# A change to a kernel

A Trainium2 kernel in raw Bass. Each change is traced through the code before it is run; then its result is given, and at the end why.

## The inputs

From the reference program:

~~~python
kernel_name = 'mk_xattn_seq_d4_seqx_r4_0c6d8c'
~~~

The reference program's inputs, by name, type and shape:

~~~text
x: float32 [2, 1024, 256]
ctx_1024: float32 [2, 77, 256]
mask_1xS2_bf0: bool [1, 77]
L0_xattn_norm1_scale: float32 [256]
L0_xattn_norm2_scale: float32 [256]
L0_xattn_Wq: float32 [256, 256]
L0_xattn_bq: float32 [256]
L0_xattn_Wk: float32 [256, 256]
L0_xattn_bk: float32 [256]
L0_xattn_Wv: float32 [256, 256]
L0_xattn_bv: float32 [256]
L0_xattn_Wz: float32 [256, 256]
L0_xattn_bz: float32 [256]
L0_xattn_Wgz: float32 [256, 256]
L0_xattn_bgz: float32 [256]
L0_xattn_Wgh: float32 [256, 256]
L0_xattn_bgh: float32 [256]
L0_xattn_Wg1: float32 [256, 64]
L0_xattn_bg1: float32 [64]
L0_xattn_Wg2: float32 [64, 256]
L0_xattn_bg2: float32 [256]
L0_xattn_Wgc1: float32 [256, 64]
L0_xattn_bgc1: float32 [64]
L0_xattn_Wgc2: float32 [64, 256]
L0_xattn_bgc2: float32 [256]
L0_xattn_Awq: float32 [256, 256]
L0_xattn_abq: float32 [256]
L0_xattn_Awk: float32 [256, 256]
L0_xattn_abk: float32 [256]
L0_xattn_Awv: float32 [256, 256]
L0_xattn_abv: float32 [256]
L0_xattn_Awo: float32 [256, 256]
L0_xattn_abo: float32 [256]
L0_xattn_Wf1: float32 [256, 1024]
L0_xattn_bf1: float32 [1024]
L0_xattn_Wf2: float32 [1024, 256]
L0_xattn_bf2: float32 [256]
L1_xattn_norm1_w: float32 [256]
L1_xattn_norm1_b: float32 [256]
L1_xattn_norm2_w: float32 [256]
L1_xattn_norm2_b: float32 [256]
L1_xattn_norm3_w: float32 [256]
L1_xattn_norm3_b: float32 [256]
L1_xattn_gamma1: float32 [256]
L1_xattn_gamma2: float32 [256]
L1_xattn_fc1_w: float32 [4, 256]
L1_xattn_fc1_b: float32 [4]
L1_xattn_fc2_w: float32 [256, 4]
L1_xattn_fc2_b: float32 [256]
L2_xattn_Wq: float32 [256, 256]
L2_xattn_bq: float32 [256]
L2_xattn_Wk: float32 [256, 256]
L2_xattn_bk: float32 [256]
L2_xattn_Wv: float32 [256, 256]
L2_xattn_bv: float32 [256]
L2_xattn_Wo: float32 [256, 256]
L2_xattn_ln_gamma: float32 [256]
L2_xattn_ln_beta: float32 [256]
L3_xattn_m_norm_w: float32 [256]
L3_xattn_in_proj_w: float32 [256, 1288]
L3_xattn_conv_w: float32 [768, 4]
L3_xattn_conv_b: float32 [768]
L3_xattn_dt_bias: float32 [8]
L3_xattn_A_log: float32 [8]
L3_xattn_D_skip: float32 [8]
L3_xattn_gnorm_w: float32 [512]
L3_xattn_out_proj_w: float32 [512, 256]
L3_xattn_ca_ln_w: float32 [256]
L3_xattn_ca_ln_b: float32 [256]
L3_xattn_Wq: float32 [256, 256]
L3_xattn_Wk: float32 [256, 256]
L3_xattn_Wv: float32 [256, 256]
L3_xattn_Wo: float32 [256, 256]
~~~

## The kernel

This version passes the check below. Parts that the changes do not touch are left out, as marked.

~~~python
from contextlib import ExitStack
import numpy as np
import concourse.bass as bass
from concourse import mybir
F32 = mybir.dt.float32
BF16 = mybir.dt.bfloat16
I32 = mybir.dt.int32
U8 = mybir.dt.uint8
ALU = mybir.AluOpType
ACT = mybir.ActivationFunctionType
AX = mybir.AxisListType
P = 128
B, S, D, M = 2, 1024, 256, 77
DC = D // P
T = 512
J = S // T
SUB = T // P
SLOTS = 8
ROWC = -(-SLOTS * M // P)
HALF = 4 * M
DI, DS, HM, PD = 512, 128, 8, 64
XBC = (DI + 2 * DS) // P
TAPS = 4
SWEEPS_BF, SWEEPS_F = 2, 3
FALLBACK_TEST = ALU.is_lt
TOL = 2.0 ** -20
def layout():
    vec, at = {}, 0
# ... lines 29 to 51 left out
CONST = {"ident": (0, 128), "mean": (128, 256), "last": (256, 384),
         "future": (396, 524), "ones": (524, 652), "eps6": (652, 653), "eps5": (653, 654), "neg": (660, 661), "sel": (661, 665), "half": (665, 667), "head": (667, 675), "row": (675, 678), "same": (678, 806), "copy": (806, 934)}
NCONST = 934
# ... lines 55 to 57 left out
    def put(name, v):
        c[:, CONST[name][0]:CONST[name][1]] = v
# ... lines 60 to 79 left out
def xattn_stack_kernel(nc, xT, ctxT, mask, maskc, vecs, m0, m1, m2, rows6, consts, outT):
    vcol, nvec, mats, sizes = layout()
    with ExitStack() as ctx:
        def sb(name, shape, dt=F32):
            return ctx.enter_context(nc.sbuf_tensor(name, shape, dt))
        sems = {}
        SHARED = (
# ... lines 87 to 103 left out
            (("p1", 16), ("g7_mm0", 8)),
            (("rep_mm", 8), ("g7_mm1", 8)),
            (("mn", 16), ("s70", 8)),
            (("us", 4), ("s71", 8)),
            (("ys", 4), ("yr0", 8)),
            (("p2", 32), ("yr1", 8)),
# ... lines 110 to 114 left out
            (("p2e", 32), ("iev1", 10 * J)),
            (("o6_mm", 4 * B), ("dm_mm0", 8)),
# ... lines 117 to 127 left out
        before, home = {}, {}
# ... lines 129 to 133 left out
        STARTED = {"vector": ("opg", "x1", "x3", "y", "xh")}
# ... lines 135 to 137 left out
        def begin(eng, engine):
            for name in STARTED[engine]:
                eng.sem_inc(sem(name), 1)
        def sem(name):
            name = home.get(name, name)
            if name not in sems:
                sems[name] = ctx.enter_context(nc.semaphore(name))
            return sems[name]
        def after(name, n):
            return sem(name), n + before.get(name, 0)
        X = sb("X", [P, DC, B, S])
        CX = sb("CX", [P, DC, B * M])
        CN = sb("CN", [P, NCONST])
        VC = sb("VC", [P, nvec])
        WA = sb("WA", [P, sizes[0]])
        WB = sb("WB", [P, sizes[2]])
        KB = sb("KB", [P, B * S])
        VB = sb("VB", [P, B * 12 * P])
        KF = sb("KF", [P, 2, 2, B, M])
        VS = sb("VS", [M, 2, B, D])
        CB = sb("CB", [P, 32])
        MX = sb("MX", [P, B, 2, SLOTS])
        IR = sb("IR", [P, B * J, SUB])
        RS = sb("RS", [P, B, 2, SLOTS])
        ARENA = 26640
        AR = sb("AR", [P, ARENA])
        ps = ctx.enter_context(nc.psum_tensor("ps", [P, 8, 512], F32))
        def cn(name, rows=P):
            return CN[0:rows, CONST[name][0]:CONST[name][1]]
        def v(name, k=0):
            return VC[:, vcol[name][0] + k:vcol[name][0] + k + 1]
        def w(name, chunks):
            which, lo, hi = mats[name]
            return (WA, WA, WB)[which][:, lo:hi].rearrange("p (c n) -> p c n", c=chunks)
        class Carver:
            def __init__(self, at=0):
                self.at = at
            def take(self, *shape, parts=P):
                n = int(np.prod(shape))
                a = AR[0:parts, self.at:self.at + n]
                self.at += n
                assert self.at <= ARENA, self.at
                if len(shape) == 1:
                    return a
                names = "abcdef"[:len(shape)]
                pat = "p (" + " ".join(names) + ") -> p " + " ".join(names)
                return a.rearrange(pat, **{k: s for k, s in zip(names[:-1], shape[:-1])})
        c1 = Carver()
        XN = c1.take(DC, B, S)
        H = c1.take(DC, B, J, T + 1)
        lower = c1.at
        Z = c1.take(DC, B, S)
        ZG = c1.take(DC, B, S)
        OPG = c1.take(DC, B, S)
        sweeps_at = c1.at
        UG = [[c1.take(T) for _ in range(DC)] for _ in range(B)]
        GZ = [[c1.take(T) for _ in range(DC)] for _ in range(B)]
        AA = [[c1.take(T) for _ in range(DC)] for _ in range(B)]
        HB = VB[:, 0:DC * B * J * (T + 2) // 2].bitcast(BF16).rearrange(
            "p (c b j s) -> p c b j s", c=DC, b=B, j=J)
        WGB = KB[:, 0:DC * D // 2].bitcast(BF16).rearrange(
            "p (c n) -> p c n", c=DC)
        OKC = sb("OKC", [P, 8])
        TOT = sb("TOT", [1, 4])
        FLAG = sb("FLAG", [1, 4], I32)
        UX = sb("UX", [P, 4, DC, B])
        c1b = Carver(sweeps_at)
        SQ = [c1b.take(DC, T) for _ in range(B)]
        RT = [c1b.take(T) for _ in range(B)]
        GG = [c1b.take(T) for _ in range(B)]
        UNITS = range(B * J)
# ... lines 209 to 211 left out
        GB = [c1c.take(DC, T) for _ in range(B)]
        assert c1c.at <= lower
        c3 = Carver(lower)
        QS = [c3.take(DC, T) for _ in range(B)]
        PX = [c3.take(8 * T + 256) for _ in range(B)]
        PT = [a[:, 0:6 * T].rearrange("p (k t) -> p k t", k=6) for a in PX]
        ST = [c3.take(DC, T) for _ in range(B)]
        PF = [[a[:, 6 * T + k * ROWC * P:6 * T + (k + 1) * ROWC * P] for k in range(2)] for a in PX]
        PTX = [a[0:M, 0:8 * T].rearrange("m (s r t) -> m s r t", s=2, r=4) for a in PX]
        MXP = [VB[:, b * 1024:b * 1024 + T].rearrange("p (s n) -> p s n", s=SUB) for b in range(B)]
        MXT = [VB[:, b * 1024 + T:b * 1024 + 2 * T] for b in range(B)]
        PR = [[PF[b][k][:, 0:SLOTS * M].rearrange("p (h m) -> p h m", h=SLOTS) for k in range(2)] for b in range(B)]
        XC = [c3.take(DC, T) for _ in range(B)]
        RTB = [c3.take(T) for _ in range(B)]
        FH = [[QS[b][:, k, :] if k < 2 else PT[b][:, k - 2, :] for k in range(8)] for b in range(B)]
        KEPT = sb("KEPT", [P, DC * B * M + 2 * D + 2 * P + B * 32])
        NXS = KEPT[:, 0:DC * B * M].rearrange("p (c n) -> p c n", c=DC)
        ECA, ECB = (KEPT[:, DC * B * M + k * D:DC * B * M + (k + 1) * D] for k in range(2))
        G6, GS = (KEPT[:, DC * B * M + 2 * D + k * P:DC * B * M + 2 * D + (k + 1) * P] for k in range(2))
        NF = KEPT[0:M, DC * B * M + 2 * D + 2 * P:].rearrange("m (b n) -> m b n", b=B)
        c4 = Carver(DC * B * S)
        R6 = c4.take(5, D)
        CXC = c4.take(DC, B * M)
        CSQ = c4.take(DC, B * M)
        CRT = c4.take(B * M)
# ... lines 237 to 243 left out
        U5 = c4r.take(T)
        WU = c4r.take(T)
        VR = c4r.take(T)
        U6 = c4r.take(T)
        UTK = c4r.take(SUB, P)
        USR = c4r.take(B, S)
        YSR = c4r.take(B, S)
        MN = c4r.take(B, SUB * J)
        assert c4r.at <= lower
        PE1 = [PX[k // 4][:, (k % 4) * T:(k % 4 + 1) * T] for k in range(8)]
        O6 = [[PX[b][:, (4 + h) * T:(5 + h) * T] for h in range(2)] for b in range(B)]
        RD = [[XC[b][:, h, :] for h in range(2)] for b in range(B)]
        MX4 = VB[:, 0:J * SUB * P].rearrange("p (t n) -> p t n", n=P)
# ... lines 257 to 260 left out
        XBW = XBC * (T + TAPS - 1)
        xb = [c7.take(XBW) for _ in range(B)]
        XB = [a.rearrange("p (c n) -> p c n", c=XBC) for a in xb]
        CV = [c7.take(XBC, T) for _ in range(B)]
        ZF = [c7.take(4, T) for _ in range(B)]
        ef = [c7.take(4 * T) for _ in range(B)]
        EF = [a.rearrange("p (c t) -> p c t", c=4) for a in ef]
        XN3 = [c7.take(DC, T) for _ in range(B)] + [KB[:, k * DC * T:(k + 1) * DC * T].rearrange("p (c t) -> p c t", c=DC) for k in range(B)]
        STATE = [c7.take(DI) for _ in range(B)]
        RN = [c7.take(T) for _ in range(B)]
        BT = [c7.take(P) for _ in range(B)]
        HIST = [c7.take(XBC, TAPS - 1) for _ in range(B)]
        IDB = c7.take(P // 2).bitcast(BF16)
        FUTB = c7.take(P // 2).bitcast(BF16)
# ... lines 275 to 277 left out
        DM = [xb[b][:, 0:1024].rearrange("p (h n) -> p h n", h=HM) for b in range(B)]
        DTX, WX, SE, YT = ([xb[b][:, k:k + 512] for b in range(B)] for k in (1024, 1536, 2048, 2560))
        LAM, ETR, DTR, LR = (ef[0][:, k * T:(k + 1) * T] for k in range(4))
        WR, RR = (ef[1][:, k * T:(k + 1) * T] for k in range(2))
        PARTL = [ef[1][:, 2 * T + k * T // 2:2 * T + (k + 1) * T // 2].bitcast(BF16) for k in range(3)]
        DTM, WM, EEN = (VB[:, k * T:(k + 1) * T].rearrange("p (s n) -> p s n", s=SUB) for k in range(3))
        LP = [VB[:, 3 * T + q * T // 2:3 * T + (q + 1) * T // 2].bitcast(BF16) for q in UNITS]
        D8 = VB[:, 5 * T:6 * T].bitcast(BF16).rearrange("p (h n) -> p h n", h=HM)
        TOT6 = sb("TOT6", [P, 2])
        MKU = sb("MKU", [P, -(-M // 4)], I32)
        MKC = sb("MKC", [P, 1], I32)
        ONE2 = sb("ONE2", [M, 2, 32])
        ONEP = {p: (CN[0:M, CONST["ones"][0]:CONST["ones"][0] + 32],) for p in ("a0", "a3")}
        ONEP["a2"] = (ONE2[:, 0, :], ONE2[:, 1, :])
        KEEP = sb("KEEP", [P, M])
        NEG3 = sb("NEG3", [P, HALF], BF16)
        ONESB = sb("ONESB", [P, P], BF16)
        class Chain:
            PER = 160
            def __init__(self, eng, name):
                self.eng, self.sem, self.base, self.n, self.j = eng, sem(name), 0, 0, 0
            def link(self, ins):
                self.n += 1
                ins.then_inc(self.sem, 1)
                self.eng.wait_ge(self.sem, self.j * self.PER + (self.base + self.n))
            def enter(self, j):
                self.base += self.n
                self.n, self.j = 0, j
            def turn(self):
                assert self.n < self.PER, self.n
                self.eng.sem_inc(self.sem, self.PER - self.n)
            def leave(self, trips):
                self.base += self.PER * trips
                self.n, self.j = 0, 0
        def mm(out, lhsT, rhs, first=True, last=True):
            return nc.tensor.matmul(out, lhsT, rhs, start=first, stop=last)
        def nk(j, per, k):
            return j * per + (k + 1)
        def n2(j, b):
            return nk(j, B, b)
        def tj(j):
            return bass.ds(j * T, T)
        def feat(w_, c, mo):
            return w_[:, c, mo * P:(mo + 1) * P]
        def bc(a, n, axis):
            a = a.unsqueeze(axis)
            shape = list(a.shape)
            shape[axis] = n
            return a.broadcast_to(shape)
        def bank(b, k):
            return ps[:, 4 * b + k, :]
        def bank1(q, k):
            return ps[:, 2 * q + k, :]
        def part_of(q):
            return q % B, slice(q // B * T, (q // B + 1) * T)
        def rows(q):
            return slice(32 * q, 32 * q + 32)
        BS = range(B)
        vidx = {"CQb": 0, "gcb": 2, "zgb": 3, "xob": 5, "q3b": 7, "A": 9, "negm": 10, "xb2": 11}
        def cb(name, k=0):
            return CB[:, vidx[name] + k:vidx[name] + k + 1]
        CQ = w("WqT", 2)
        CG = w("WkT", 2)
        NORMS = {"r1": 0, "r2": B * J, "l1": 2 * B * J, "x3": 3 * B * J, "r3": 4 * B * J, "l3": 5 * B * J}
        CENTRED = {"l1": 0, "x3": B * J, "l3": 2 * B * J}
        RT_OF = {"r1": RTR1, "r2": RTB, "l1": RT1, "x3": RTB, "r3": RT7, "l3": RTB}
        LAYER = {"a0": 0, "a2": 1, "a3": 2}
        SETS = {"a0": 0, "a2": 2 * B * J, "a3": 6 * B * J}
        CHUNKS = {"a0": 0, "a2": 4 * J, "a3": 8 * J}
        KEYS = {"a0": 0, "a2": 2, "a3": 6}
        PARTS = {"a0": 1, "a2": 2, "a3": 1}
        def norm_pe(pe, p, j, sq, mean, units=BS, at=bank, meanwhile=None):
            if mean:
                for b in units:
                    pe.wait_ge(*after("norm_sum", CENTRED[p] + n2(j, b)))
                    mm(at(b, 0), cn("mean"), sq[b][:, 0, :]).then_inc(sem("norm_mean"), 1)
            if meanwhile:
                meanwhile(0)
                meanwhile(1)
            for b in units:
                pe.wait_ge(*after("norm_sqs", NORMS[p] + n2(j, b)))
                mm(at(b, 1), cn("mean"), sq[b][:, 0, :]).then_inc(sem("norm_ms"), 1)
        def norm_act(act, p, j, src, sq, eps, mean, xc=None, units=BS, at=bank):
            for b in units:
                if mean:
                    act.wait_ge(*after("norm_xc", CENTRED[p] + n2(j, b)))
                nc.scalar.activation(sq[b][:, :, :], xc[b] if mean else src(b), ACT.Square).then_inc(sem("norm_sq"), 1)
            nc.scalar.preload_act_table_set("natural_log_exp_and_others")
            for b in units:
                rt = RT_OF[p][b]
                act.wait_ge(*after("norm_ms", NORMS[p] + n2(j, b)))
                nc.scalar.activation(rt, at(b, 1), ACT.Ln, bias=cn(eps)).then_inc(sem("norm_ln"), 1)
                act.wait_ge(*after("norm_ln", NORMS[p] + n2(j, b)))
                nc.scalar.activation(rt, rt, ACT.Exp, scale=-0.5).then_inc(sem("norm_rt"), 1)
# ... lines 372 to 384 left out
        K_BANK, V_BANK = {"a0": 2, "a2": 6, "a3": 0}, {"a0": 6, "a2": 5, "a3": 2}
        def keys_pe(pe, p, wk):
            for g in range(2):
                for c in range(DC):
                    last = mm(ps[:, K_BANK[p] + g, 0:B * M], feat(wk, c, g), CX[:, c, :], c == 0, c == DC - 1)
                last.then_inc(sem("kv_kp"), 1)
        def values_pe(pe, p, wv):
            for b in BS:
                for c in range(DC):
                    last = mm(ps[0:M, V_BANK[p], b * D:(b + 1) * D], CX[:, c, b * M:(b + 1) * M], wv[:, c, :], c == 0, c == DC - 1)
            last.then_inc(sem("kv_vp"), 1)
        def prep_act(act, p):
            act.wait_ge(*after("kv_vp", LAYER[p] + 1))
            if PARTS[p] == 1:
                nc.scalar.activation(VS[:, 0, :, :].rearrange("m b n -> m (b n)"), ps[0:M, V_BANK[p], :], ACT.Copy).then_inc(sem("kv_vs"), 1)
                return
            act.wait_ge(*after("vz", 1))
            for k in range(2):
                half = slice(16 * k, 16 * k + 16)
                ins = nc.scalar.activation(VS[:, k, :, :].rearrange("m b (h n) -> m (b h) n", n=32)[:, :, half],
                                           ps[0:M, V_BANK[p], :].rearrange("m (h n) -> m h n", n=32)[:, :, half], ACT.Copy)
            ins.then_inc(sem("kv_vs"), 1)
        def prep_dve(dve, p, bias):
            for g in range(2):
                keys = ps[:, K_BANK[p] + g, 0:B * M]
                dve.wait_ge(*after("kv_kp", 2 * LAYER[p] + g + 1))
                if p == "a3":
                    nc.vector.scalar_tensor_tensor(out=KF[:, 0, g, :, :], in0=keys.rearrange("p (b m) -> p b m", b=B), scalar=32 ** -0.5,
                                                   in1=bc(KEEP[:, :], B, 1), op0=ALU.mult, op1=ALU.mult).then_inc(sem("kv_kb"), 1)
                for k in range(PARTS[p]) if p != "a3" else ():
                    nc.vector.tensor_scalar(KF[:, k, g, :, :].rearrange("p b m -> p (b m)"), keys, v(bias, g),
                                            32 ** -0.5 if PARTS[p] == 1 else cn("half")[:, k:k + 1], ALU.add, ALU.mult).then_inc(sem("kv_kb"), 1)
        def key_sets(p):
            return [(g, k) for g in range(DC) for k in range(PARTS[p])]
        def nset(p, j, i, b):
            return SETS[p] + nk(j, DC * PARTS[p] * B, i * B + b)
        def nchunk(p, j, g, b):
            return CHUNKS[p] + nk(j, DC * B, g * B + b)
        def nunit(p, j, b):
            return LAYER[p] * B * J + n2(j, b)
# ... lines 425 to 442 left out
                    last = nc.tensor.transpose(bank(b, 0)[:, s * P:(s + 1) * P], MXP[b][:, s, :], cn("ident"))
# ... lines 444 to 496 left out
        def lin_pe(pe, sig, j, wname_or_ap, rhs, order, ready=None, batches=BS):
            for b in batches:
                if ready is not None:
                    ready(b)
                for mo in range(DC):
                    for c in range(DC):
                        last = mm(bank(b, order[mo]), feat(wname_or_ap, c, mo), rhs(b, c), c == 0, c == DC - 1)
                    last.then_inc(sem(sig), 1)
# ... lines 505 to 521 left out
        def of(name, b):
            return name + "01"[b]
        block = ctx.enter_context(nc.Block())
        def xs(b, j):
            return X[:, :, b, tj(j)]
# ... lines 527 to 551 left out
        def _(pool):
            nc.gpsimd.dma_start(X[:, :, :, :].rearrange("p c b s -> p (c b s)"), xT).then_inc(sem("ld_x"), 16)
            pool.wait_ge(*after("ld_ffn", 16))
            pool.wait_ge(*after("h", 8 * (SWEEPS_BF + SWEEPS_F + 2)))
            for c in range(DC):
                nc.gpsimd.tensor_scalar(w("Wf1", 2)[:, c, :], w("Wf1", 2)[:, c, :], v("n2", c), None, ALU.mult).then_inc(sem("wf1"), 1)
            nc.gpsimd.memset(VB[:, 0:B * 1024], 0.0).then_inc(sem("mz"), 1)
            pool.wait_ge(*after("x1", B * J))
            nc.gpsimd.memset(MX4.rearrange("p t n -> p (t n)"), 0.0).then_inc(sem("mz"), 1)
            nc.gpsimd.memset(VS[:, :, :, :].rearrange("m k b n -> m (k b n)"), 0.0).then_inc(sem("vz"), 1)
            nc.gpsimd.memset(ONE2[:, :, :].rearrange("m k n -> m (k n)"), 0.0).then_inc(sem("oz"), 1)
            pool.wait_ge(*after("oz", 1))
            for k in range(2):
                nc.gpsimd.memset(ONE2[:, k, 16 * k:16 * k + 16], 1.0).then_inc(sem("oz"), 1)
            for q in UNITS:
                pool.wait_ge(*after("b1_ri", q + 1))
                pr = PR[q % B][q // B][:, 0:4, 0:M]
                nc.gpsimd.tensor_tensor(pr, pr, bc(RS[:, q % B, q // B, 0:4], M, 2), ALU.mult).then_inc(sem("b1_pn"), 1)
            pool.wait_ge(*after("um", B))
            nc.gpsimd.memset(VB[:, 0:B * 1024], 0.0).then_inc(sem("mz"), 1)
            pool.wait_ge(*after("x3", 4 * J))
            for b in BS:
                nc.gpsimd.memset(STATE[b], 0.0).then_inc(sem("m0"), 1)
            h3 = lambda a: a.rearrange("p (h n) -> p h n", h=HM)
            for piece, b, j, s in mamba_order():
                if piece == "s1":
                    q = B * j + b
                    pool.wait_ge(*after(of("dtx", b), 4 * j + s + 1))
                    nc.gpsimd.tensor_tensor(h3(WX[b]), h3(DTX[b]), bc(WM[:, s, 32 * q:32 * q + HM], PD, 2), ALU.mult).then_inc(sem(of("wx", b)), 1)
            for b in BS:
                pool.wait_ge(*after(of("x4", b), J))
            nc.gpsimd.memset(VB[:, 0:B * 1024], 0.0).then_inc(sem("mz"), 1)
        @block.tensor
        def _(pe):
# ... lines 586 to 593 left out
                last = nc.tensor.transpose(ps[:, 6, c * P:(c + 1) * P], F6C[:, c * P:(c + 1) * P], cn("ident"))
# ... lines 595 to 597 left out
                last = nc.tensor.transpose(ps[:, 7, c * P:(c + 1) * P], E6[:, c * P:(c + 1) * P], cn("ident"))
# ... lines 599 to 660 left out
            def sweep(j, hin, wgt):
                for q in range(2 * B):
                    jj, b = q // B, q % B
                    pe.wait_ge(*after("h", nk(j, 8, 2 * q + 1)))
                    for mo in range(DC):
                        for c in range(DC):
                            last = mm(bank(b, 2 * jj + mo), wgt[:, c, mo * P:(mo + 1) * P], hin[:, c, b, jj, 0:T], c == 0, False)
                        last = mm(bank(b, 2 * jj + mo), cn("ident"), ZG[:, mo, b, jj * T:(jj + 1) * T], False, True)
                        last.then_inc(sem("hm"), 1)
# ... lines 670 to 680 left out
            def queries(j):
                lin_pe(pe, "q0_mm", j, CQ, lambda b, c: XN[:, c, b, tj(j)], (0, 1))
# ... lines 683 to 746 left out
                    last = nc.tensor.transpose(bank1(q, 1)[0:M, s * P:(s + 1) * P], PR[q % B][q // B][:, s, 0:M], cn("ident"))
# ... lines 748 to 768 left out
                last = nc.tensor.transpose(ps[:, 1, s * P:(s + 1) * P], U6[:, s * P:(s + 1) * P], cn("ident"))
# ... lines 770 to 772 left out
            for q in UNITS:
                mm(ps[:, q, :], cn("copy")[rows(q)], U6[rows(q)]).then_inc(sem("rep_mm"), 1)
            pe.wait_ge(*after("kv_kb", KEYS["a2"] + 4))
            pe.wait_ge(*after("kv_vs", LAYER["a2"] + 1))
            pe.wait_ge(*after("v_ln", 1))
            for q in UNITS:
                mm(ps[:, 4 + q, :], GS[rows(q)], U6[rows(q)]).then_inc(sem("rep_mm"), 1)
            pe.wait_ge(*after("us", B * J))
            pe.wait_ge(*after("ys", B * J))
            def maxima(b, t):
                if t >= 2:
                    pe.wait_ge(*after("mn", 8 * b + t - 1))
                for half in range(2):
                    g = (2 * t + half) % 4
                    last = mm(bank(b, 2 * (t % 2) + half), USR[rows(g), b, t * P:(t + 1) * P], YSR[rows(g), b, half * T:(half + 1) * T])
                last.then_inc(sem("p1"), 1)
            def turned(b):
                pe.wait_ge(*after("mx4", b + 1))
                for t in range(SUB * J):
                    last = nc.tensor.transpose(bank(b, t // 4)[:, (t % 4) * P:(t % 4 + 1) * P], MX4[:, t, :], cn("ident"))
                last.then_inc(sem("mr_mm"), 1)
            def weights(b, half, k):
                n = 16 * b + 8 * half + k
                if k >= 3 or half:
                    pe.wait_ge(*after("p2e", n - 2))
                g = k % 4
                mm(bank(b, n % 3), YSR[rows(g), b, k * P:(k + 1) * P], USR[rows(g), b, half * T:(half + 1) * T]).then_inc(sem("p2"), 1)
            def values(b, half, i):
                n = 2 * b + half
                pe.wait_ge(*after("p2e", 16 * b + 8 * half + 4 * i + 4))
                if i == 0 and half:
                    pe.wait_ge(*after("o6c", n))
                for g in range(4):
                    k = 4 * i + g
                    last = mm(bank(b, 3)[rows(g)], UTK[:, g, 32 * (B * i + b):32 * (B * i + b) + 32], PE1[k], i == 0, i == 1)
                last.then_inc(sem("o6_mm"), 1)
            def dens(b):
                for half in range(2):
                    pe.wait_ge(*after("o6c", 2 * b + half + 1))
                    mm(bank(b, half), cn("row")[:, 1:2].broadcast_to([P, P]), O6[b][half]).then_inc(sem("den_mm"), 1)
            def tail(b):
                for half in range(2):
                    q = B * half + b
                    for mo in range(DC):
                        pe.wait_ge(*after("d_ln", 2 * b + half + 1))
                        to = bank(b, 2 + mo if half == 0 else mo)
                        mm(to, ECA[rows(q), mo * P:(mo + 1) * P], U5[rows(q)], True, False)
                        if mo == 0:
                            pe.wait_ge(*after("oo", 2 * b + half + 1))
                        mm(to, ECB[:, mo * P:(mo + 1) * P], O6[b][half], False, True).then_inc(sem("x2_mm"), 1)
            for t in range(SUB * J):
                maxima(0, t)
            for t in range(2):
                maxima(1, t)
            turned(0)
            pe.wait_ge(*after("um", 1))
            for half in range(2):
                for k in range(SUB * J):
                    weights(0, half, k)
                    if half == 0 and k < 6:
                        maxima(1, k + 2)
                    if k >= 5 and k % 4 == 1:
                        values(0, half, 0)
                values(0, half, 1)
                if half == 0:
                    turned(1)
            pe.wait_ge(*after("um", 2))
            for half in range(2):
                for k in range(SUB * J):
                    weights(1, half, k)
                    if k == 5:
                        values(1, half, 0)
                    if k == 3:
                        tail(0) if half else dens(0)
                values(1, half, 1)
            dens(1)
            tail(1)
            pe.wait_ge(*after("x2", 4 * B))
            def queries2(j, batches):
                lin_pe(pe, "q2_mm", j, w("Wq2", 2), lambda b, c: X[:, c, b, tj(j)], (2, 3), None, batches)
            def half_of_layer2(j, meanwhile=None):
                pe.wait_ge(*after("x3", j * 4))
                attn_pe(pe, "a2", j)
                for b in BS:
                    pe.wait_ge(*after("att_ctx", nchunk("a2", j, 1, b)))
                    for mo in range(DC):
                        for c in range(DC):
                            last = mm(bank(b, mo), feat(w("Wo2", 2), c, mo), ST[b][:, c, :], c == 0, c == DC - 1)
                        last.then_inc(sem("o2_mm"), 1)
                for b in BS:
                    pe.wait_ge(*after("o2", nk(j, 4, 2 * b + 1)))
                norm_pe(pe, "x3", j, ST, True, meanwhile=meanwhile)
# ... lines 865 to 903 left out
                    pe.wait_ge(sem("rows"), 1)
                    for k in range(SUB):
                        last = nc.tensor.transpose(ps[:, 4, k * P:(k + 1) * P], DTR[:, k * P:(k + 1) * P], cn("ident"))
                    for k in range(SUB):
                        last = nc.tensor.transpose(ps[:, 6, k * P:(k + 1) * P], LR[:, k * P:(k + 1) * P], cn("ident"))
# ... lines 909 to 911 left out
                        last = nc.tensor.transpose(ps[:, 5, k * P:(k + 1) * P], WR[:, k * P:(k + 1) * P], cn("ident"))
                    last.then_inc(sem("rows_mm"), 1)
                    pe.wait_ge(sem("ltm"), 1)
                    mm(ps[:, 7, :], cn("last"), RN[0]).then_inc(sem("een_mm"), 1)
# ... lines 916 to 936 left out
                        last = nc.tensor.transpose(bank(b, 0)[:, c * P:(c + 1) * P], CV[b][:, c, sub], cn("ident"))
                    last.then_inc(sem(of("xt_mm", b)), 1)
                    nc.tensor.transpose(bank(b, 1)[:, 0:P], CV[b][:, 4, sub], cn("ident"))
# ... lines 940 to 990 left out
        def _(act):
# ... lines 992 to 1025 left out
            def gates(j):
                for q in range(2 * B):
                    jj, b = q // B, q % B
                    for mo in range(DC):
                        act.wait_ge(*after("hm", nk(j, 8, 2 * q + mo)))
                        act.wait_ge(*after("h", nk(j, 8, 4 + 2 * q + mo)))
                        nc.scalar.activation(UG[b][mo], bank(b, 2 * jj + mo), ACT.Sigmoid).then_inc(sem("g"), 1)
# ... lines 1033 to 1083 left out
            for q in UNITS:
                act.wait_ge(*after("b1_tr", q + 1))
                nc.scalar.activation(PT1[q], bank1(q, 1)[0:M, :], ACT.Copy).then_inc(sem("b1_pt"), 1)
            act.wait_ge(*after("h4_mm", 1))
            nc.scalar.activation(U5, ps[:, 0, :], ACT.Gelu, bias=v("fc1b")).then_inc(sem("h4"), 1)
            nc.scalar.preload_act_table_set("natural_log_exp_and_others")
            nc.scalar.activation(cb("A"), v("alog"), ACT.Exp).then_inc(sem("expa"), 1)
            prep_act(act, "a2")
            act.wait_ge(*after("var_mm", 1))
            nc.scalar.activation(VR, ps[:, 4, :], ACT.Ln, bias=cn("eps5")).then_inc(sem("v_ln"), 1)
            act.wait_ge(*after("v_ln", 1))
            nc.scalar.activation(VR, VR, ACT.Exp, scale=-0.5).then_inc(sem("v_r"), 1)
            act.wait_ge(*after("ut_mm", 1))
            nc.scalar.activation(UTK.rearrange("p s n -> p (s n)"), ps[:, 1, :], ACT.Copy).then_inc(sem("ut"), 1)
            for q in UNITS:
                b, span = part_of(q)
                act.wait_ge(*after("rep_mm", q + 1))
                nc.scalar.activation(USR[:, b, span], ps[:, q, :], ACT.Copy).then_inc(sem("us"), 1)
            def weights(b, half):
                for k in range(SUB * J):
                    n = 16 * b + 8 * half + k
                    act.wait_ge(*after("p2", n + 1))
                    if n >= 8 and k % 4 == 0:
                        act.wait_ge(*after("o6_mm", (n - 8) // 4 + 1))
                    nc.scalar.activation(PE1[k], bank(b, n % 3), ACT.Exp).then_inc(sem("p2e"), 1)
            def dens(b):
                for half in range(2):
                    act.wait_ge(*after("den_mm", 2 * b + half + 1))
                    nc.scalar.activation(RD[b][half], bank(b, half), ACT.Ln).then_inc(sem("d_ln"), 1)
                for half in range(2):
                    act.wait_ge(*after("d_ln", 2 * b + half + 1))
                    nc.scalar.activation(RD[b][half], RD[b][half], ACT.Exp, scale=-1.0).then_inc(sem("d_r"), 1)
            for half in range(2):
                weights(0, half)
            weights(1, 0)
            dens(0)
            weights(1, 1)
            dens(1)
            with act.Fori(0, J) as j:
                for b in BS:
                    for mo in range(DC):
                        act.wait_ge(*after("q2_mm", nk(j, 4, 2 * b + mo)))
                        nc.scalar.activation(QS[b][:, mo, :], bank(b, 2 + mo), ACT.Identity, bias=v("bq2", mo)).then_inc(sem("att_q"), 1)
                attn_act(act, "a2", j)
                norm_act(act, "x3", j, None, ST, "eps5", True, XC)
# ... lines 1129 to 1131 left out
            act.wait_ge(sem("dt1"), 1)
            nc.scalar.activation(ETR, ETR, ACT.Exp, scale=-1.0).then_inc(sem("et"), 1)
            act.wait_ge(sem("et"), 1)
            nc.scalar.activation(ETR, ETR, ACT.Ln, bias=cn("ones")[:, 0:1]).then_inc(sem("l1p"), 1)
            act.wait_ge(sem("led"), 1)
            nc.scalar.activation(WR, WR, ACT.Exp).then_inc(sem("ew"), 1)
            for piece, b, j, s in mamba_order():
                n = 4 * j + s
# ... lines 1140 to 1191 left out
        def _(dve):
            begin(dve, "vector")
            ch = Chain(dve, "dve_step")
            TT, TS, STT = nc.vector.tensor_tensor, nc.vector.tensor_scalar, nc.vector.scalar_tensor_tensor
# ... lines 1196 to 1361 left out
            TS(U5, U5, cn("row")[:, 0:1], None, ALU.add).then_inc(sem("u5"), 1)
# ... lines 1363 to 1384 left out
            ET_A = cb("A")
# ... lines 1386 to 1388 left out
            ch.link(TT(U6, U5, VR, ALU.mult))
            TS(U6, U6, cn("row")[:, 1:2], None, ALU.add).then_inc(sem("u6"), 1)
            for q in UNITS:
                b, span = part_of(q)
                dve.wait_ge(*after("rep_mm", B * J + q + 1))
                TS(YSR[:, b, span], ps[:, 4 + q, :], cn("row")[:, 2:3], None, ALU.add).then_inc(sem("ys"), 1)
            for c in range(4):
                TS(w("Wout", 4)[:, c, :], w("Wout", 4)[:, c, :], v("gnw", c), None, ALU.mult)
            def maxima(b, t):
                dve.wait_ge(*after("p1", 8 * b + t + 1))
                nc.vector.tensor_reduce(MN[:, b, t:t + 1], ps[:, 4 * b + 2 * (t % 2):4 * b + 2 * (t % 2) + 2, :].rearrange("p k n -> p (k n)"), AX.X, ALU.max,
                                        negate=True).then_inc(sem("mn"), 1)
            def turned(b):
                dve.wait_ge(*after("mn", 8 * b + 8))
                if b == 0:
                    dve.wait_ge(*after("mz", 2))
                else:
                    dve.wait_ge(*after("mr_mm", 1))
                nc.vector.tensor_copy(MX4.rearrange("p t (g n) -> p t g n", g=4)[:, :, :, 6], bc(MN[:, b, :], 4, 2)).then_inc(sem("mx4"), 1)
                dve.wait_ge(*after("mr_mm", b + 1))
                TT(USR[:, b, :], USR[:, b, :], ps[:, 4 * b:4 * b + 2, :].rearrange("p k n -> p (k n)"), ALU.add).then_inc(sem("um"), 1)
            def kept(b, half):
                dve.wait_ge(*after("o6_mm", 4 * b + 2 * half + 2))
                nc.vector.tensor_copy(O6[b][half], bank(b, 3)).then_inc(sem("o6c"), 1)
            def tail(b):
                for half in range(2):
                    dve.wait_ge(*after("d_r", 2 * b + half + 1))
                    dve.wait_ge(*after("o6c", 2 * b + half + 1))
                    TT(O6[b][half], O6[b][half], RD[b][half], ALU.mult).then_inc(sem("oo"), 1)
                for half in range(2):
                    for mo in range(DC):
                        xd = X[:, mo, b, half * T:(half + 1) * T]
                        dve.wait_ge(*after("x2_mm", 4 * b + 2 * half + mo + 1))
                        TT(xd, bank(b, 2 + mo if half == 0 else mo), xd, ALU.add).then_inc(sem("x2"), 1)
            for t in range(SUB * J):
                maxima(0, t)
            for t in range(2):
                maxima(1, t)
            turned(0)
            for t in range(2, SUB * J):
                maxima(1, t)
            kept(0, 0)
            turned(1)
            kept(0, 1)
            tail(0)
            for half in range(2):
                kept(1, half)
            tail(1)
            dve.wait_ge(*after("x2", 4 * B))
            dve.wait_ge(*after("mz", 3))
            with dve.Fori(0, J) as j:
                ch.enter(j)
                attn_dve(dve, "a2", j)
                for b in BS:
                    for mo in range(DC):
                        xd = X[:, mo, b, tj(j)]
                        dve.wait_ge(*after("o2_mm", nk(j, 4, 2 * b + mo)))
                        STT(out=xd, in0=bank(b, mo), scalar=cb("xb2", mo), in1=xd, op0=ALU.add, op1=ALU.add).then_inc(sem("o2"), 1)
                dve.wait_ge(*after("o2", nk(j, 4, 3)))
                norm_dve(dve, "x3", j, lambda b: xs(b, j), RTB, lambda b: XC[b], True, XC, ST)
                for b in BS:
                    dve.wait_ge(*after("norm_xn", NORMS["x3"] + n2(j, b)))
                    for c in range(DC):
                        TS(X[:, c, b, tj(j)], XC[b][:, c, :], v("lg2", c), v("lb2", c), ALU.mult, ALU.add).then_inc(sem("x3"), 1)
                ch.turn()
            ch.leave(J)
# ... lines 1455 to 1470 left out
            ins.then_inc(sem("rows"), 1)
            dve.wait_ge(sem("rows"), 1)
# ... lines 1473 to 1553 left out
def pack_cols(a, n):
    out = np.zeros((n * P,), np.float32)
    a = np.asarray(a).reshape(-1)
    out[:a.size] = a
    return out.reshape(n, P).T
def kernel(**inputs):
# ... lines 1560 to 1565 left out
    def chunks(a):
        k, n = a.shape
        return a.reshape(k // P, P, n).transpose(1, 0, 2).reshape(P, -1)
    vecs = np.zeros((P, nvec), f)
    def put(name, a, n):
        vecs[:, vcol[name][0]:vcol[name][1]] = pack_cols(a, n)
# ... lines 1572 to 1592 left out
    def putm(name, a):
        which, lo, hi = mats[name]
        packs[which][:, lo:hi] = a
# ... lines 1596 to 1625 left out
    args = [nc.dram_tensor(f"in_{k}", a.shape, mybir.dt.from_np(a.dtype), kind="ExternalInput").ap() for k, a in arrays.items()]
    out = nc.dram_tensor("out", (P, DC, B, S), F32, kind="ExternalOutput").ap()
# ... lines 1628 to 1632 left out
~~~

## The check

Each version is built for the chip and then run in the instruction-level simulator with its race detector on. The run must end, and the outputs must be finite and agree with the reference within bounds. A version can fail by a data race, a semaphore race, a deadlock, NaN or inf, wrong values, a read of memory that it has not written, or a refusal by the build. The simulator fills memory that was never written with NaN and refuses most reads of bytes that still belong to an earlier tile.

## Change 1, to the kernel above

~~~diff
--- before.py
+++ after.py
@@ -101,19 +101,19 @@
             (("xr", B * J), ("dm1", 8)),
             (("wf1", 2), ("wx0", 8)),
             (("ad", 16), ("iev0", 10 * J)),
-            (("p1", 16), ("g7_mm0", 8)),
+            (("p1", 8), ("g7_mm0", 8)),
             (("rep_mm", 8), ("g7_mm1", 8)),
-            (("mn", 16), ("s70", 8)),
-            (("us", 4), ("s71", 8)),
+            (("mn", 8), ("s70", 8)),
+            (("us", 4), ("xev", 2), ("s71", 8)),
             (("ys", 4), ("yr0", 8)),
-            (("p2", 32), ("yr1", 8)),
+            (("p2", 12), ("yr1", 8)),
             (("mx4", B), ("y70", 8)),
             (("mr_mm", B), ("y71", 8)),
             (("o6c", 2 * B), ("cv0", 6 * J)),
             (("oo", 2 * B), ("cv1", 6 * J)),
             (("um", B), ("wx1", 8)),
-            (("p2e", 32), ("iev1", 10 * J)),
-            (("o6_mm", 4 * B), ("dm_mm0", 8)),
+            (("p2e", 12), ("iev1", 10 * J)),
+            (("e_mm", 2), ("o6_mm", 4 * B), ("dm_mm0", 8)),
             (("den_mm", 2 * B), ("dm_mm1", 8)),
             (("b1_ri", B * J), ("x40", J)),
             (("b1_pn", B * J), ("x41", J)),
@@ -250,9 +250,12 @@
         YSR = c4r.take(B, S)
         MN = c4r.take(B, SUB * J)
         assert c4r.at <= lower
-        PE1 = [PX[k // 4][:, (k % 4) * T:(k % 4 + 1) * T] for k in range(8)]
-        O6 = [[PX[b][:, (4 + h) * T:(5 + h) * T] for h in range(2)] for b in range(B)]
-        RD = [[XC[b][:, h, :] for h in range(2)] for b in range(B)]
+        PE1 = [PX[n][:, 0:8 * T] for n in range(2)]
+        XE = [PX[1][:, mo * 4 * T:(mo + 1) * 4 * T] for mo in range(DC)]
+        O6 = [QS[n // 2][:, n % 2, :] for n in range(2 * B)]
+        RD = [XC[n // 2][:, n % 2, :] for n in range(2 * B)]
+        FREE = (0, 1, 2, 4, 5, 6, 0, 1)
+        GROUPS = ((0, 3), (3, 6), (6, 8))
         MX4 = VB[:, 0:J * SUB * P].rearrange("p (t n) -> p t n", n=P)
         XC1, SQ1 = XC + QS, ST + [PT[b][:, 0:2] for b in range(B)]
         RT1 = RTB + [PT[b][:, 2] for b in range(B)]
@@ -567,6 +570,10 @@
                 pool.wait_ge(*after("b1_ri", q + 1))
                 pr = PR[q % B][q // B][:, 0:4, 0:M]
                 nc.gpsimd.tensor_tensor(pr, pr, bc(RS[:, q % B, q // B, 0:4], M, 2), ALU.mult).then_inc(sem("b1_pn"), 1)
+            for mo in range(DC):
+                pool.wait_ge(*after("xev", mo + 1))
+                xd = X[:, mo, :, :].rearrange("p b (h t) -> p h b t", h=J)
+                nc.gpsimd.tensor_tensor(xd, xd, XE[mo].rearrange("p (h b t) -> p h b t", h=J, b=B), ALU.add).then_inc(sem("xe"), 1)
             pool.wait_ge(*after("um", B))
             nc.gpsimd.memset(VB[:, 0:B * 1024], 0.0).then_inc(sem("mz"), 1)
             pool.wait_ge(*after("x3", 4 * J))
@@ -779,74 +786,88 @@
                 mm(ps[:, 4 + q, :], GS[rows(q)], U6[rows(q)]).then_inc(sem("rep_mm"), 1)
             pe.wait_ge(*after("us", B * J))
             pe.wait_ge(*after("ys", B * J))
-            def maxima(b, t):
-                if t >= 2:
-                    pe.wait_ge(*after("mn", 8 * b + t - 1))
-                for half in range(2):
-                    g = (2 * t + half) % 4
-                    last = mm(bank(b, 2 * (t % 2) + half), USR[rows(g), b, t * P:(t + 1) * P], YSR[rows(g), b, half * T:(half + 1) * T])
+            def half_set(n):
+                return 4 * (n % 2)
+            def linear(mo, to):
+                for q in UNITS:
+                    last = mm(ps[:, to + q, :], ECA[rows(q), mo * P:(mo + 1) * P], U5[rows(q)])
+                last.then_inc(sem("e_mm"), 1)
+            def maxima(b, i, to):
+                for g in range(4):
+                    t, half = 2 * i + g // 2, g % 2
+                    last = mm(ps[:, to + g, :], USR[rows(g), b, t * P:(t + 1) * P], YSR[rows(g), b, half * T:(half + 1) * T])
                 last.then_inc(sem("p1"), 1)
-            def turned(b):
+            def turned(b, to):
                 pe.wait_ge(*after("mx4", b + 1))
                 for t in range(SUB * J):
-                    last = nc.tensor.transpose(bank(b, t // 4)[:, (t % 4) * P:(t % 4 + 1) * P], MX4[:, t, :], cn("ident"))
+                    last = nc.tensor.transpose(ps[:, to + t // 4, (t % 4) * P:(t % 4 + 1) * P], MX4[:, t, :], cn("ident"))
                 last.then_inc(sem("mr_mm"), 1)
-            def weights(b, half, k):
-                n = 16 * b + 8 * half + k
-                if k >= 3 or half:
-                    pe.wait_ge(*after("p2e", n - 2))
-                g = k % 4
-                mm(bank(b, n % 3), YSR[rows(g), b, k * P:(k + 1) * P], USR[rows(g), b, half * T:(half + 1) * T]).then_inc(sem("p2"), 1)
-            def values(b, half, i):
-                n = 2 * b + half
-                pe.wait_ge(*after("p2e", 16 * b + 8 * half + 4 * i + 4))
-                if i == 0 and half:
-                    pe.wait_ge(*after("o6c", n))
+            linear(0, 0)
+            maxima(0, 0, 4)
+            pe.wait_ge(*after("xev", 1))
+            maxima(0, 1, 0)
+            pe.wait_ge(*after("mn", 1))
+            maxima(0, 2, 4)
+            pe.wait_ge(*after("mn", 2))
+            maxima(0, 3, 0)
+            pe.wait_ge(*after("mn", 3))
+            maxima(1, 0, 4)
+            turned(0, 0)
+            pe.wait_ge(*after("mn", 5))
+            linear(1, 4)
+            pe.wait_ge(*after("um", 1))
+            maxima(1, 1, 0)
+            pe.wait_ge(*after("xev", 2))
+            maxima(1, 2, 4)
+            pe.wait_ge(*after("mn", 6))
+            maxima(1, 3, 0)
+            turned(1, 4)
+            def weights(n, m):
+                b, half = n // 2, n % 2
+                first, past = GROUPS[m]
+                order = 3 * n + m
+                if order == 0:
+                    pe.wait_ge(*after("mn", 8))
+                elif order == 1:
+                    pe.wait_ge(*after("um", 2))
+                else:
+                    pe.wait_ge(*after("p2e", order - 1))
+                for k in range(first, past):
+                    g = k % 4
+                    last = mm(ps[:, half_set(order) + k - first, :], YSR[rows(g), b, k * P:(k + 1) * P], USR[rows(g), b, half * T:(half + 1) * T])
+                last.then_inc(sem("p2"), 1)
+            def values(n, i):
+                b = n // 2
+                pe.wait_ge(*after("p2e", 3 * n + 2 + i))
+                if n >= 2 and i == 0:
+                    pe.wait_ge(*after("d_ln", n - 1))
                 for g in range(4):
                     k = 4 * i + g
-                    last = mm(bank(b, 3)[rows(g)], UTK[:, g, 32 * (B * i + b):32 * (B * i + b) + 32], PE1[k], i == 0, i == 1)
+                    last = mm(ps[rows(g), half_set(n) + 3, :], UTK[:, g, 32 * (B * i + b):32 * (B * i + b) + 32], PE1[n % 2][:, k * T:(k + 1) * T], i == 0, i == 1)
                 last.then_inc(sem("o6_mm"), 1)
-            def dens(b):
-                for half in range(2):
-                    pe.wait_ge(*after("o6c", 2 * b + half + 1))
-                    mm(bank(b, half), cn("row")[:, 1:2].broadcast_to([P, P]), O6[b][half]).then_inc(sem("den_mm"), 1)
-            def tail(b):
-                for half in range(2):
-                    q = B * half + b
-                    for mo in range(DC):
-                        pe.wait_ge(*after("d_ln", 2 * b + half + 1))
-                        to = bank(b, 2 + mo if half == 0 else mo)
-                        mm(to, ECA[rows(q), mo * P:(mo + 1) * P], U5[rows(q)], True, False)
-                        if mo == 0:
-                            pe.wait_ge(*after("oo", 2 * b + half + 1))
-                        mm(to, ECB[:, mo * P:(mo + 1) * P], O6[b][half], False, True).then_inc(sem("x2_mm"), 1)
-            for t in range(SUB * J):
-                maxima(0, t)
-            for t in range(2):
-                maxima(1, t)
-            turned(0)
-            pe.wait_ge(*after("um", 1))
-            for half in range(2):
-                for k in range(SUB * J):
-                    weights(0, half, k)
-                    if half == 0 and k < 6:
-                        maxima(1, k + 2)
-                    if k >= 5 and k % 4 == 1:
-                        values(0, half, 0)
-                values(0, half, 1)
-                if half == 0:
-                    turned(1)
-            pe.wait_ge(*after("um", 2))
-            for half in range(2):
-                for k in range(SUB * J):
-                    weights(1, half, k)
-                    if k == 5:
-                        values(1, half, 0)
-                    if k == 3:
-                        tail(0) if half else dens(0)
-                values(1, half, 1)
-            dens(1)
-            tail(1)
+            def den(n):
+                pe.wait_ge(*after("o6c", n + 1))
+                mm(ps[:, half_set(n) + 3, :], cn("row")[:, 1:2].broadcast_to([P, P]), O6[n]).then_inc(sem("den_mm"), 1)
+            for n in range(2 * B):
+                weights(n, 0)
+                if n:
+                    values(n - 1, 1)
+                weights(n, 1)
+                if n:
+                    den(n - 1)
+                weights(n, 2)
+                values(n, 0)
+            values(3, 1)
+            def output(n):
+                pe.wait_ge(*after("oo", n + 1))
+                for mo in range(DC):
+                    if n == 3:
+                        pe.wait_ge(*after("x2", mo + 1))
+                    mm(ps[:, FREE[2 * n + mo], :], ECB[:, mo * P:(mo + 1) * P], O6[n]).then_inc(sem("x2_mm"), 1)
+            output(0)
+            den(3)
+            for n in range(1, 2 * B):
+                output(n)
             pe.wait_ge(*after("x2", 4 * B))
             def queries2(j, batches):
                 lin_pe(pe, "q2_mm", j, w("Wq2", 2), lambda b, c: X[:, c, b, tj(j)], (2, 3), None, batches)
@@ -1099,26 +1120,30 @@
                 b, span = part_of(q)
                 act.wait_ge(*after("rep_mm", q + 1))
                 nc.scalar.activation(USR[:, b, span], ps[:, q, :], ACT.Copy).then_inc(sem("us"), 1)
-            def weights(b, half):
-                for k in range(SUB * J):
-                    n = 16 * b + 8 * half + k
-                    act.wait_ge(*after("p2", n + 1))
-                    if n >= 8 and k % 4 == 0:
-                        act.wait_ge(*after("o6_mm", (n - 8) // 4 + 1))
-                    nc.scalar.activation(PE1[k], bank(b, n % 3), ACT.Exp).then_inc(sem("p2e"), 1)
-            def dens(b):
-                for half in range(2):
-                    act.wait_ge(*after("den_mm", 2 * b + half + 1))
-                    nc.scalar.activation(RD[b][half], bank(b, half), ACT.Ln).then_inc(sem("d_ln"), 1)
-                for half in range(2):
-                    act.wait_ge(*after("d_ln", 2 * b + half + 1))
-                    nc.scalar.activation(RD[b][half], RD[b][half], ACT.Exp, scale=-1.0).then_inc(sem("d_r"), 1)
-            for half in range(2):
-                weights(0, half)
-            weights(1, 0)
-            dens(0)
-            weights(1, 1)
-            dens(1)
+            for mo in range(DC):
+                act.wait_ge(*after("e_mm", mo + 1))
+                nc.scalar.activation(XE[mo], ps[:, 4 * mo:4 * mo + 4, :].rearrange("p q n -> p (q n)"), ACT.Copy).then_inc(sem("xev"), 1)
+            def weights(n, m):
+                first, past = GROUPS[m]
+                to = 4 * ((3 * n + m) % 2)
+                act.wait_ge(*after("p2", 3 * n + m + 1))
+                nc.scalar.activation(PE1[n % 2][:, first * T:past * T], ps[:, to:to + past - first, :].rearrange("p k n -> p (k n)"), ACT.Exp).then_inc(sem("p2e"), 1)
+            def den(n):
+                act.wait_ge(*after("den_mm", n + 1))
+                nc.scalar.activation(RD[n], ps[:, 4 * (n % 2) + 3, :], ACT.Ln).then_inc(sem("d_ln"), 1)
+                act.wait_ge(*after("d_ln", n + 1))
+                nc.scalar.activation(RD[n], RD[n], ACT.Exp, scale=-1.0).then_inc(sem("d_r"), 1)
+            for n in range(2 * B):
+                if n == 1:
+                    act.wait_ge(*after("xe", 2))
+                elif n:
+                    act.wait_ge(*after("o6_mm", 2 * n - 2))
+                weights(n, 0)
+                weights(n, 1)
+                if n:
+                    den(n - 1)
+                weights(n, 2)
+            den(3)
             with act.Fori(0, J) as j:
                 for b in BS:
                     for mo in range(DC):
@@ -1394,46 +1419,51 @@
                 TS(YSR[:, b, span], ps[:, 4 + q, :], cn("row")[:, 2:3], None, ALU.add).then_inc(sem("ys"), 1)
             for c in range(4):
                 TS(w("Wout", 4)[:, c, :], w("Wout", 4)[:, c, :], v("gnw", c), None, ALU.mult)
-            def maxima(b, t):
-                dve.wait_ge(*after("p1", 8 * b + t + 1))
-                nc.vector.tensor_reduce(MN[:, b, t:t + 1], ps[:, 4 * b + 2 * (t % 2):4 * b + 2 * (t % 2) + 2, :].rearrange("p k n -> p (k n)"), AX.X, ALU.max,
+            def maxima(b, i, at):
+                dve.wait_ge(*after("p1", 4 * b + i + 1))
+                nc.vector.tensor_reduce(MN[:, b, 2 * i:2 * i + 2], ps[:, at:at + 4, :].rearrange("p (t k) n -> p t (k n)", t=2), AX.X, ALU.max,
                                         negate=True).then_inc(sem("mn"), 1)
             def turned(b):
-                dve.wait_ge(*after("mn", 8 * b + 8))
+                dve.wait_ge(*after("mn", 4 * b + 4))
                 if b == 0:
                     dve.wait_ge(*after("mz", 2))
                 else:
                     dve.wait_ge(*after("mr_mm", 1))
                 nc.vector.tensor_copy(MX4.rearrange("p t (g n) -> p t g n", g=4)[:, :, :, 6], bc(MN[:, b, :], 4, 2)).then_inc(sem("mx4"), 1)
+            def lowered(b, at):
                 dve.wait_ge(*after("mr_mm", b + 1))
-                TT(USR[:, b, :], USR[:, b, :], ps[:, 4 * b:4 * b + 2, :].rearrange("p k n -> p (k n)"), ALU.add).then_inc(sem("um"), 1)
-            def kept(b, half):
-                dve.wait_ge(*after("o6_mm", 4 * b + 2 * half + 2))
-                nc.vector.tensor_copy(O6[b][half], bank(b, 3)).then_inc(sem("o6c"), 1)
-            def tail(b):
-                for half in range(2):
-                    dve.wait_ge(*after("d_r", 2 * b + half + 1))
-                    dve.wait_ge(*after("o6c", 2 * b + half + 1))
-                    TT(O6[b][half], O6[b][half], RD[b][half], ALU.mult).then_inc(sem("oo"), 1)
-                for half in range(2):
-                    for mo in range(DC):
-                        xd = X[:, mo, b, half * T:(half + 1) * T]
-                        dve.wait_ge(*after("x2_mm", 4 * b + 2 * half + mo + 1))
-                        TT(xd, bank(b, 2 + mo if half == 0 else mo), xd, ALU.add).then_inc(sem("x2"), 1)
-            for t in range(SUB * J):
-                maxima(0, t)
-            for t in range(2):
-                maxima(1, t)
+                TT(USR[:, b, :], USR[:, b, :], ps[:, at:at + 2, :].rearrange("p k n -> p (k n)"), ALU.add).then_inc(sem("um"), 1)
+            for i in range(4):
+                maxima(0, i, 4 * (i % 2 == 0))
             turned(0)
-            for t in range(2, SUB * J):
-                maxima(1, t)
-            kept(0, 0)
+            maxima(1, 0, 4)
+            lowered(0, 0)
+            for i in range(1, 4):
+                maxima(1, i, 4 * (i % 2 == 0))
             turned(1)
-            kept(0, 1)
-            tail(0)
-            for half in range(2):
-                kept(1, half)
-            tail(1)
+            lowered(1, 4)
+            def kept(n):
+                dve.wait_ge(*after("o6_mm", 2 * n + 2))
+                nc.vector.tensor_copy(O6[n], ps[:, 4 * (n % 2) + 3, :]).then_inc(sem("o6c"), 1)
+            def scaled(n):
+                dve.wait_ge(*after("d_r", n + 1))
+                dve.wait_ge(*after("o6c", n + 1))
+                TT(O6[n], O6[n], RD[n], ALU.mult).then_inc(sem("oo"), 1)
+            def added(n):
+                b, half = n // 2, n % 2
+                for mo in range(DC):
+                    xd = X[:, mo, b, half * T:(half + 1) * T]
+                    dve.wait_ge(*after("x2_mm", 2 * n + mo + 1))
+                    TT(xd, ps[:, FREE[2 * n + mo], :], xd, ALU.add).then_inc(sem("x2"), 1)
+            kept(0)
+            for n in range(1, 2 * B):
+                scaled(n - 1)
+                kept(n)
+            dve.wait_ge(*after("xe", 2))
+            added(0)
+            scaled(3)
+            for n in range(1, 2 * B):
+                added(n)
             dve.wait_ge(*after("x2", 4 * B))
             dve.wait_ge(*after("mz", 3))
             with dve.Fori(0, J) as j:
~~~

### Trace

1. The hunks in diff order.
 - SHARED: `p1` 8, `mn` 8, `p2` 12, `p2e` 12; `xev` (2) follows `us`; `e_mm` (2) precedes `o6_mm`.
 - Views: `PE1` is two rows of 8T in PX; `XE` is PX[1] in two halves; `O6` moves to QS; `RD` stays in XC with a flat index; `FREE` and `GROUPS` are new.
 - Pool: two adds of `XE[mo]` into X, increment `xe`.
 - PE: `linear`, four-bank `maxima`, `turned`, grouped `weights`, `values`, `den`, `output`.
 - ACT: `XE` copies, grouped Exp, `den` per n.
 - DVE: reduces over four banks, `lowered`, `kept`, `scaled`, `added`.

2. Counts. `maxima` runs 4 times per b on PE and DVE, so p1 = mn = 8. `weights` runs 4 times 3, so p2 = p2e = 12. `e_mm` is 2 and `o6_mm` is 4 times 2 = 8 = 4*B. `den_mm`, `o6c` and `oo` are 4; `x2_mm` and `x2` are 8. Those listed in `SHARED` equal their entries. Does a three-name entry work? The loop that fills `before` and `home` is left out. With cumulative offsets, `xev` 1 means value 5, after four `us` increments by the same engine, and `o6_mm` n means n+2, after both `e_mm` from PE. PE waits for `us` 4 before `linear`, so no `xev` can meet that wait.

3. Maxima phase, banks. PE enters after us 4 (ACT left banks 0-3) and ys 4 (DVE left 4-7). `linear(0, 0)` fills 0-3 and `maxima(0, 0, 4)` fills 4-7. After xev 1, `maxima(0, 1, 0)`. After mn 1, (0,2) at 4; mn 2, (0,3) at 0; mn 3, (1,0) at 4. `turned(0, 0)` waits mx4 1, which DVE gives after mn 4, so banks 0-1 are free. After mn 5, `linear(1, 4)`; after um 1, (1,1) at 0; after xev 2, (1,2) at 4; after mn 6, (1,3) at 0. `turned(1, 4)` follows mx4 2, hence mn 8. DVE's `4 * (i % 2 == 0)` gives 4,0,4,0 for b=0, then 4 and 0,4,0 for b=1: the same banks. ACT reads `4 * mo:4 * mo + 4`, also the same.

4. Reduction shape: four banks become [P,2,1024], giving `MN[:, b, 2 * i:2 * i + 2]`. Bank to+g holds t = 2i+g//2, half = g%2, so each pair of banks is one t. Is MX4 overwritten early? For b=1, DVE waits mr_mm 1. The Pool memset of VB still waits um 2, after the second transposes.

5. Does `linear` read finished U5 and ECA? U5's printed writes precede DVE's `ys`. The ECA write is left out, but Pool's printed body never writes it, and neither the DVE code after `ys` nor the ACT code after `us` does. Within the printed structure an ECA write by either engine lies before an increment that PE waited for. Each q has its own row group and its own bank, so the row-tile collision in the Trainium skill's page "PSUM — Partial Sum Buffer" does not arise.

6. XE and X. `XE[1]` covers PX[1] 4T to 8T, over old PR. The PR transposes are earlier on PE than `e_mm`, and matmuls complete in program order, so ACT's wait covers them. The XE order is q = 2*half+b; `"p (h b t) -> p h b t"` has h outermost, matching the old q = B*half+b. The Pool add is fp32 SBUF only, with partition plus three free dims of X; its engine reaches SBUF and no PSUM operand appears. The skill's SBUF page describes a 4-D tensor layout, which this fits. X accesses by DVE, ACT and PE in the earlier phase are ordered by ys, us and `e_mm` before `xev`. DVE waits `xe` 2 before `added(0)`. ACT overwrites PX[1] only after `xe` 2 at n = 1.

7. Weights phase. Orders 0, 1, 2 use banks 0-2, 4-6, 0-1. Order 0 follows um 1 and mn 8; order 1 follows um 2; order k follows p2e k-1, the read of the set two groups back. ACT uses the same parity and slices `first * T:past * T`. `values(0, 0)` waits p2e 2, which covers k 0-5; `values(0, 1)` waits p2e 3. PE1 reuse: n=2 waits o6_mm 2 (both values of n=0), n=3 waits 4.

8. Accumulator banks: n uses 3, 7, 3, 7, outside the weight banks. `values(2, 0)` waits d_ln 1, after DVE's `kept(0)` and ACT's Ln on bank 3; n=3 waits d_ln 2 for bank 7. Each g writes its own quadrant with a start at i=0. A `first_mm` clears only its bank and quadrants, so the four groups keep their bits, and no other matmul enters bank 3 between i=0 and i=1 (`den(n-1)` uses the other one).

9. Deadlock question, n=1: PE runs weights(1,0) (p2e 2), values(0,1) (p2e 3), weights(1,1) (p2e 3), den(0) (o6c 1), weights(1,2) (p2e 4), values(1,0) (p2e 5). DVE `kept(0)` needs o6_mm 2, already issued. ACT runs Exp 4 and 5, then den(0), whose matmul does not depend on Exp 6. n=2: values(1,1) needs p2e 6, given after den(0); den(1) needs o6c 2, after `scaled(0)` and o6_mm 4. n=3 repeats the pattern: p2e 8, 9, 9, o6c 3, p2e 10, then p2e 11 with d_ln 2; the last values wait p2e 12. ACT's wait for `xe` 2 depends only on Pool and `xev` 2. No cycle.

10. Tail. `output(0)` uses banks 0, 1, read by ACT before p2e 12. `den(3)` then writes bank 7 after o6c 4. DVE: added(0) needs x2_mm 2, then scaled(3) needs d_r 4 from den(3), both issued before any need for oo 4. Outputs 1 and 2 use 2, 4, 5, 6; output 3 reuses 0 and 1 after x2 1 and x2 2. DVE reads `FREE[2 * n + mo]` alike. `scaled` overwrites O6 only after d_r, hence after the den matmul read it.

11. O6 in QS: is QS live? It last served as XC1 or query storage, whose exact readers are partly left out. Work on PE, ACT and DVE before this phase is ordered ahead of DVE's `kept` by o6_mm and its chain. The next writer is ACT after q2_mm, which follows x2 8, after every O6 read. ACT writes RD in XC after den_mm, as a view of XC used before. KEPT, U5, UTK, USR and YSR, which this phase reads, are not in QS.

12. Weighing: no fault follows from the printed lines. The riskiest new access is Pool's update of X with XE in PX[1]; `dve.wait_ge(*after("xe", 2))` and `act.wait_ge(*after("xe", 2))` close both sides. Residual doubt lies in the hidden SHARED loop, the spare semaphore for `xe`, and hidden users of QS. The forecast is a pass.

Verdict before the run: it passes the check (chance of passing: 83 in 100).

### Result

The version passed the check. It also gave the right result on a Trainium2 chip.

## Why change 1 passed

A near version deadlocked:

~~~text
DeadlockException: Deadlock detected!
simulate(): machine quiescent with 60 timeline(s) still parked — deadlock:
  core 0 I-1264: parked on SemWait { wait: SyncWait { sync_type: semaphore, id: 123, ant_name: Some("us_xev_s71"), wait_mode: sem_ge_imm, wait_value: Some(5), wait_reg: None }, receive_overhead_ns: 29 }
  core 0 I-131: parked on SemWait { wait: SyncWait { sync_type: semaphore, id: 123, ant_name: Some("us_xev_s71"), wait_mode: sem_ge_imm, wait_value: Some(5), wait_reg: None }, receive_overhead_ns: 35 }
[cut]
~~~

From that version to this one:

~~~diff
--- before.py
+++ after.py
@@ -114,5 +114,5 @@
             (("um", B), ("wx1", 8)),
             (("p2e", 12), ("iev1", 10 * J)),
-            (("o6_mm", 4 * B), ("e_mm", 2), ("dm_mm0", 8)),
+            (("e_mm", 2), ("o6_mm", 4 * B), ("dm_mm0", 8)),
             (("den_mm", 2 * B), ("dm_mm1", 8)),
             (("b1_ri", B * J), ("x40", J)),
~~~

Each entry of `SHARED` puts several names on one semaphore, and `after(name, n)` returns `n + before.get(name, 0)`. The printed name `us_xev_s71` with `wait_value: Some(5)` fits offsets that add up in listed order, 4 for `us` plus 1 for `xev`. The loop that fills `before` is left out. The deciding rule comes from the code and the message: names must be listed in the order their increments happen.

The PE issues both `e_mm` increments in `linear`, before any `o6_mm`. In `(("e_mm", 2), ("o6_mm", 4 * B), ("dm_mm0", 8))`, `e_mm` 1 is value 1 and `o6_mm` n is n+2, so the order holds.

The near version lists `o6_mm` first, so `e_mm` 1 becomes value 9. Only one increment arrives from `linear(0, 0)`. ACT therefore stays at `act.wait_ge(*after("e_mm", mo + 1))` and never increments `xev`. The PE stops at `pe.wait_ge(*after("xev", 1))`, and Pool stops at its own `xev` wait. Both are waits for 5 on `us_xev_s71`, like the two shown. The message names no engines, so I-1264 and I-131 are likely these two. ACT's own wait is likely in the cut part. The PE cannot reach `values`, which would supply the missing counts, so the cycle is closed.

The trace in hindsight. The forecast was right. Step 2 decided it: "`o6_mm` n means n+2, after both `e_mm` from PE" is the order that the near version breaks. It did not say what the reverse listing would cost. The recounts of 8, 12, 8 and 4 increments, the `p2e` waits up to 12 and the `FREE` banks agree with the code.



Step 2 assumed cumulative offsets from a left-out loop; the message's value 5 supports it. Step 5 on `ECA` and step 11 on earlier readers of QS rested partly on left-out lines. The simulator pass settles the doubts of step 12 for the checker, and the chip run gave the right result.

To carry over. When a new signal joins a list of names that share one counting semaphore through added offsets, check that the names stand in the order in which their increments happen, and work out the absolute value of the new signal's first wait.
